# A change to a kernel

A Trainium2 kernel in raw Bass. Each change is traced through the code before it is run; then its result is given, and at the end why.

## The inputs

From the reference program:

~~~python
kernel_name = 'mk_decoder_postln_d2_seqx_r8_f0df78'
~~~

The reference program's inputs, by name, type and shape:

~~~text
x: float32 [8, 128, 512]
ctx_4096: float32 [8, 128, 512]
L0_attn_W_in: float32 [2048, 512]
L0_attn_conv_w: float32 [1024, 4]
L0_attn_conv_b: float32 [1024]
L0_attn_W_x: float32 [64, 1024]
L0_attn_W_dt: float32 [1024, 32]
L0_attn_b_dt: float32 [1024]
L0_attn_A_log: float32 [1024, 16]
L0_attn_D: float32 [1024]
L0_attn_W_out: float32 [512, 1024]
L0_ffn_qweight: int32 [512, 512]
L0_ffn_scales: float32 [512, 8]
L0_ffn_zeros: float32 [512, 8]
L0_ffn_lora_A: float32 [16, 512]
L0_ffn_lora_B: float32 [512, 16]
L0_ffn_bias: float32 [512]
L1_attn_Win: float32 [64, 512]
L1_attn_bin: float32 [64]
L1_attn_ln1_w: float32 [4, 64]
L1_attn_ln1_b: float32 [4, 64]
L1_attn_phz_re: float32 [4, 64]
L1_attn_phz_im: float32 [4, 64]
L1_attn_lc_re: float32 [4, 64]
L1_attn_lc_im: float32 [4, 64]
L1_attn_sc_lin: float32 [4, 64]
L1_attn_ln2_w: float32 [4, 64]
L1_attn_ln2_b: float32 [4, 64]
L1_attn_W1: float32 [4, 256, 64]
L1_attn_b1: float32 [4, 256]
L1_attn_W2: float32 [4, 64, 256]
L1_attn_b2: float32 [4, 64]
L1_attn_lnl_w: float32 [64]
L1_attn_lnl_b: float32 [64]
L1_attn_Wout: float32 [512, 64]
L1_attn_bout: float32 [512]
L1_xattn_Wq: float32 [512, 4096]
L1_xattn_bq: float32 [4096]
L1_xattn_Wkv: float32 [512, 2048]
L1_xattn_bkv: float32 [2048]
L1_xattn_Wo: float32 [4096, 512]
L1_xattn_bo: float32 [512]
L1_ffn_route_w: float32 [8, 512]
L1_ffn_A: float32 [8, 16, 512]
L1_ffn_Bw: float32 [8, 512, 16]
~~~

## The kernel

This version passes the check below. Parts that the changes do not touch are left out, as marked.

~~~python
from contextlib import ExitStack
import numpy as np
# ... lines 3 to 8 stand in the diff
ACT = mybir.ActivationFunctionType
AX = mybir.AxisListType
P = 128
B = 8
L = 128
D = 512
KD = D // P
HB = B // 2
HT = HB * L
# ... lines 18 to 20 left out
NG = 2
GS = NS // NG
RK = 32
# ... lines 24 to 29 stand in the diff
SQ = float(1.0 / np.sqrt(128.0))
_COLS = [("convw", MD * CV), ("convb", MD), ("bdt", MD), ("alog", MD * NS), ("dskip", MD),
         ("bq", NKV * GQ), ("bk", NKV), ("bv", NKV), ("ln1w", DEPTH), ("ln1b", DEPTH),
         ("ln2w", DEPTH), ("ln2b", DEPTH), ("lnlw", 1), ("lnlb", 1), ("b1", DEPTH * 2),
         ("pre", DEPTH), ("pim", DEPTH), ("lre", DEPTH), ("lim", DEPTH), ("ident", P),
# ... lines 35 to 84 left out
def decoder_kernel(nc, xT, xtok, ctxT, ctxtok, par, rows, four, win, wx, wdt, wout, qw, sc, ze,
                   loraA, loraBT, dwin, dw1, dw2, dwout, wq, wk, wv, wo, ra, bwT, out):
    scratch = nc.dram_tensor("bc_scratch", [2, 2 * NS, HT], F32, kind="Internal").ap()
    with ExitStack() as ctx:
        def sb(name, shape, dt=F32):
            return ctx.enter_context(nc.sbuf_tensor(name, shape, dt))
        names = {}
        def sem(name):
# ... lines 93 to 99 stand in the diff
        prm = sb("prm", [P, NPAR])
        row = sb("row", [P, NROW])
        amat = sb("amat", [P, MD * NS])
        lnst = sb("lnst", [P, B, 6])
        lnmv = sb("lnmv", [P, B, 2])
# ... lines 105 to 107 left out
        def pc(name):
            a, b = COL[name]
            return prm[:, a:b]
        def rw(name):
            a, b = ROW[name]
            return row[:, a:b]
# ... lines 114 to 119 stand in the diff
        conv = part(21, 2 * HT).rearrange("p (s n) -> p s n", s=2)
        ssmsq = part(26, HB * SSM)
        ssmn = part(27, HB * SSM).rearrange("p (b c) -> p b c", b=HB)
# ... lines 123 to 160 left out
        ctxT_sb = part(64, KD * B * L).rearrange("p (k n) -> p k n", k=KD)
# ... lines 162 to 165 left out
        x2T = part(112, KD * B * L).rearrange("p (k n) -> p k n", k=KD)
# ... lines 167 to 174 left out
        dys = part(152, 2 * HT).rearrange("p (h t) -> p h t", h=2)
        dz = part(156, 2 * HT).rearrange("p (h t) -> p h t", h=2)
        df = part(160, 2 * 2 * HT).rearrange("p (h k t) -> p h k t", h=2, k=2)
        dw1_sb = part(168, DEPTH * DFF, DIM).rearrange("p (l f) -> p l f", l=DEPTH)
        dw2_sb = part(104, DEPTH * 2 * DIM).rearrange("p (l k o) -> p l k o", l=DEPTH, k=2)
        dwin_sb = part(106, KD * DIM).rearrange("p (k o) -> p k o", k=KD)
        dwout_sb = part(107, D, DIM)
# ... lines 182 to 184 left out
        dve_ = sb("dve_", [P, B])
        drs = sb("drs", [P, B])
        KT = part(0, NKV * B * L).rearrange("p (g n) -> p g n", g=NKV)
        V = part(32, B * NKV * P).rearrange("p (b n) -> p b n", b=B)
# ... lines 189 to 200 stand in the diff
        ra_sb = part(0, KD * 136).rearrange("p (k n) -> p k n", k=KD)
        bw_sb = part(3, D)
        logits = part(6, 8)
# ... lines 204 to 207 left out
        wh = part(7, P)
        whT = part(8, P)
        ls = {n: sem(n) for n in (
# ... lines 211 to 219 stand in the diff
            "wout_done",
            "x_sum", "ln_ve", "ln_rs", "x_done",
            "kf_done", "qf_done", "qf_sb", "m12_done", "corr", "es_done", "corr_read", "ee_done", "wn_done",
            "vf_done", "vri_sb", "wT_done", "wT_sb", "wf_done", "m4_done", "xat_done",
            "lora_done", "weff_done", "xTt", "xT_sb", "xbias", "ffn_done",
# ... lines 225 to 231 stand in the diff
        S = type("S", (), ls)
        block = ctx.enter_context(nc.Block())
        def lnc(stage, b):
            return stage * B + b + 1
        @block.sync
        def _(sp):
            def load(dst, src, s):
                sp.dma_start(dst, src).then_inc(s, 16)
            load(prm[:, :], par, S.par_in)
            for h in range(2):
                if h:
                    sp.wait_ge(S.y_done, MD)
                load(xTh, xT[h], S.xT_in)
# ... lines 245 to 251 stand in the diff
                        load(wdt_sb, wdt, S.wx_in)
                        load(row[:, :], rows.partition_broadcast(P), S.row_in)
                        load(x_tok[:, :, :], xtok, S.xtok_in)
                sp.wait_ge(S.ssmT_sb, h + 1)
                sp.dma_start(scratch[h], ssmT[RK:SSM, :]).then_inc(S.bc_out, 16)
                sp.wait_ge(S.bc_out, 16 * (h + 1))
# ... lines 258 to 263 left out
                for m in range(MD):
                    sp.wait_ge(S.y_done, h * MD + m + 1)
# ... lines 266 to 274 left out
            for k in range(KD):
                if k:
                    sp.wait_ge(S.deq_done, k)
                load(qw_sb[:, 0, :], qw[k], S.qw_in)
            sp.wait_ge(S.weff_done, KD)
# ... lines 280 to 282 left out
            load(dw1_sb, dw1, S.dwt_in)
            load(wv_sb, wv, S.wv_in)
            for i in range(NKV):
                if i >= 2:
# ... lines 287 to 301 stand in the diff
            for b in range(B):
                sp.wait_ge(S.x_done, lnc(5, b))
                sp.dma_start(out[b], x_tok[:, b, :]).then_inc(S.stored, 16)
            sp.wait_ge(S.stored, 16 * B)
# ... lines 306 to 324 stand in the diff
                for b in range(HB):
                    for k in range(MD):
                        last = mm(bank[2][:, b * SSM:(b + 1) * SSM], u[:, k, b * L:(b + 1) * L], wx_sb[:, k, :],
# ... lines 328 to 353 left out
                for b in range(HB):
                    if b >= 2:
                        pe.wait_ge(S.x_sum, lnc(0, h * HB + b - 2))
# ... lines 357 to 360 left out
            def correlate(b):
                pe.wait_ge(S.ctxtok_in, 16)
                pe.wait_ge(S.four_in, 16)
                if b == 0:
                    pe.wait_ge(S.x_sum, lnc(0, B - 1))
# ... lines 366 to 369 left out
                mm(bank[2][:, :], fm["k_swap"], ctx_sb[:, b, :], start=True, stop=True).then_inc(S.kf_done, 1)
                pe.wait_ge(S.x_done, lnc(0, b))
                mm(bank[0][:, :], fm["q"], x_tok[:, b, :], start=True, stop=True).then_inc(S.qf_done, 1)
# ... lines 373 to 380 left out
            def aggregate(b):
# ... lines 382 to 384 left out
                mm(bank[6][:, :], fm["v_im"], ctx_sb[:, b, :], start=True, stop=True).then_inc(S.vf_done, 1)
# ... lines 386 to 392 left out
                mm(bank[6][:, :], fm["w_im"], wT, start=True, stop=True).then_inc(S.wf_done, 1)
                pe.wait_ge(S.m4_done, b + 1)
                if b >= 1:
                    pe.wait_ge(S.x_sum, lnc(1, b - 1))
# ... lines 397 to 404 left out
            def turn(stage, b, n, bk):
                pe.wait_ge(S.x_done, lnc(stage, b))
                if n >= 2:
                    pe.wait_ge(S.xT_sb, n - 1)
                for k in range(KD):
                    last = nc.tensor.transpose(bank[bk][:, k * P:(k + 1) * P], x_tok[:, b, k * P:(k + 1) * P], ident)
                last.then_inc(S.xTt, 1)
            pe.wait_ge(S.lora_in, 32)
            for k in range(KD):
                if k >= 1:
                    pe.wait_ge(S.weff_done, k)
                mm(bank[4][:, :], lora[:, 0, k * P:(k + 1) * P], lora[:, 1, :], start=True, stop=True).then_inc(S.lora_done, 1)
            turn(1, 0, 0, 0)
            for b in range(B):
                if b + 1 < B:
                    turn(1, b + 1, b + 1, (b + 1) % 2)
                pe.wait_ge(S.xT_sb, b + 1)
                pe.wait_ge(S.weff_done, KD)
                if b >= 2:
                    pe.wait_ge(S.x_sum, lnc(2, b - 2))
# ... lines 425 to 429 left out
            for b in range(B):
                if b + 1 < B:
                    turn(2, b + 1, B + b + 1, (b + 1) % 2)
                pe.wait_ge(S.xT_sb, B + b + 1)
                pe.wait_ge(S.dwt_in, 64)
                if b == 0:
                    pe.wait_ge(S.x_sum, lnc(2, B - 1))
                for k in range(KD):
                    last = mm(bank[4 + b // HB][:, (b % HB) * DIM:(b % HB + 1) * DIM],
                              x2T[:, k, b * L:(b + 1) * L], dwin_sb[:, k, :], start=(k == 0), stop=(k == KD - 1))
                if b % HB == HB - 1:
# ... lines 441 to 467 stand in the diff
                    pe.wait_ge(S.d_f, 2 * l + h + 1)
                    for b in range(HB):
                        for k in range(2):
# ... lines 471 to 476 stand in the diff
                    last = nc.tensor.transpose(bank[4 * h][0:DIM, b * L:(b + 1) * L], dyn[:, h, b, 0:DIM], ident)
                last.then_inc(S.d_tr, 1)
            for b in range(B):
                if b % HB == 0:
# ... lines 481 to 525 stand in the diff
            for s in range(NU * HB + 4):
                v, b = s // HB, s % HB
                if s < NU * HB:
                    pe.wait_ge(S.q_sb, (v + 1) * GQ)
                    if s >= 1:
                        pe.wait_ge(S.p_es, s)
                    gb = (v // NKV) * HB + b
                    for j in range(GQ):
# ... lines 534 to 539 stand in the diff
                    if s >= 2:
                        pe.wait_ge(S.t_sb, s - 1)
                    for j in range(GQ):
                        last = nc.tensor.transpose(bank[2][:, j * P:(j + 1) * P], pn[:, j * P:(j + 1) * P], ident)
                    last.then_inc(S.t_ps, 1)
                if 2 <= s <= NU * HB + 1:
                    r = s - 2
                    rv, rb = r // HB, r % HB
                    pe.wait_ge(S.t_sb, r + 1)
                    if r >= 1:
                        pe.wait_ge(S.o_sb, r)
                    mm(bank[3][:, :], V[:, (rv // NKV) * HB + rb, (rv % NKV) * P:(rv % NKV + 1) * P], pT[:, r % 2, :],
                       start=True, stop=True).then_inc(S.av_ps, 1)
                if s >= 4:
# ... lines 554 to 572 stand in the diff
                    last = mm(bank[2][:, 0:136], x2T[:, k, b * L:(b + 1) * L], ra_sb[:, k, :],
                              start=(k == 0), stop=(k == KD - 1))
                last.then_inc(S.r_ps, 1)
                pe.wait_ge(S.r_wh, b + 1)
                nc.tensor.transpose(bank[3][:, 0:P], wh, ident).then_inc(S.wh_ps, 1)
                pe.wait_ge(S.whT_done, b + 1)
                if b >= 2:
                    pe.wait_ge(S.x_sum, lnc(5, b - 2))
                if b == 0:
                    pe.wait_ge(S.x_sum, lnc(4, B - 1))
                mm(bank[4 + b % 2][:, :], whT, bw_sb, start=True, stop=True).then_inc(S.rf_ps, 1)
        @block.scalar
        def _(act):
            def av(o, i, f, **k):
                return nc.scalar.activation(o, i, f, **k)
# ... lines 588 to 591 left out
                act.wait_ge(S.act_chain, chain[0])
            act.wait_ge(S.par_in, 16)
# ... lines 594 to 599 stand in the diff
                    av(u[:, m, :], conv[:, m % 2, :], ACT.Silu).then_inc(S.u_done, 1)
# ... lines 601 to 607 stand in the diff
                            act.wait_ge(S.conv_done, h * MD + m - 1)
                        av(xpad[:, m % 2, :, CV - 1:], bank[m % 2][:, :].rearrange("p (b t) -> p b t", b=HB),
                           ACT.Identity).then_inc(S.in_evac, 1)
                        if m >= 1:
                            silu_u(m - 1)
                    else:
                        if m == MD:
                            silu_u(MD - 1)
                        av(g[:, m - MD, :], bank[m % 2][:, :], ACT.Silu).then_inc(S.in_evac, 1)
                act.wait_ge(S.ssm_done, h + 1)
                av(ssmsq, bank[2][:, 0:HB * SSM], ACT.Square).then_inc(S.ssm_sq, 1)
                act.wait_ge(S.ssmT_done, h + 1)
                av(ssmT[:, :], bank[3][0:SSM, :], ACT.Identity).then_inc(S.ssmT_sb, 1)
                for m in range(MD):
                    act.wait_ge(S.dt_proj, h * MD + m + 1)
                    av(dt[:, m, :], bank[4 + m % 2][:, :], ACT.Abs, bias=pc("bdt")[:, m:m + 1]).then_inc(S.dt_abs, 1)
                    av(sp_r[:, m, :], bank[4 + m % 2][:, :], ACT.Relu, bias=pc("bdt")[:, m:m + 1]).then_inc(S.dt_relu, 1)
                    act.wait_ge(S.dt_abs, h * MD + m + 1)
                    av(dt[:, m, :], dt[:, m, :], ACT.Exp, scale=-1.0).then_inc(S.dt_exp, 1)
                for m in range(MD):
                    act.wait_ge(S.dt_w, h * MD + m + 1)
                    av(sp_w[:, m, :], sp_w[:, m, :], ACT.Ln).then_inc(S.dt_ln, 1)
# ... lines 630 to 643 left out
            def spectra(b):
# ... lines 645 to 647 left out
                av(qf, bank[0][:, :], ACT.Identity).then_inc(S.qf_sb, 1)
            def weights(b):
                act.wait_ge(S.es_done, b + 1)
                av(ee, es, ACT.Exp).then_inc(S.ee_done, 1)
            def products(b):
# ... lines 653 to 656 left out
                av(vri[:, 1, :], bank[6][:, :], ACT.Identity).then_inc(S.vri_sb, 1)
                act.wait_ge(S.wT_done, b + 1)
                av(wT, bank[4][:, :], ACT.Identity).then_inc(S.wT_sb, 1)
            spectra(0)
            weights(0)
            for b in range(B):
                if b + 1 < B:
                    spectra(b + 1)
                products(b)
# ... lines 666 to 711 stand in the diff
                act.wait_ge(S.q_ps, v * GQ + j + 1)
                av(qT[:, v % 2, j, :], bank[0][:, :], ACT.Identity,
# ... lines 714 to 725 stand in the diff
                    if r >= 2:
                        act.wait_ge(S.av_ps, r - 1)
                    av(pT[:, r % 2, :], bank[2][:, :], ACT.Identity).then_inc(S.t_sb, 1)
                if s >= 2:
# ... lines 730 to 743 stand in the diff
                av(whT, bank[3][:, 0:P], ACT.Identity).then_inc(S.whT_done, 1)
        def rstd(pool, stage, b):
            pool.wait_ge(S.ln_ve, lnc(stage, b))
            nc.gpsimd.tensor_tensor(lnrs[:, b:b + 1], lnve[:, b:b + 1], halfneg[:, 0:1], ALU.pow).then_inc(S.ln_rs, 1)
        @block.gpsimd
        def _(pool):
            gp = nc.gpsimd
# ... lines 751 to 755 left out
            def pad(h):
                gp.memset(xpad[:, :, :, 0:CV - 1], 0.0).then_inc(S.pad_zero, 1)
            link(gp.memset(halfneg[:, :], -0.5))
# ... lines 759 to 768 stand in the diff
                for m in range(MD):
                    pool.wait_ge(S.dtu_done, h * MD + m + 1)
# ... lines 771 to 781 left out
            for k in range(KD):
# ... lines 783 to 785 left out
                gp.tensor_tensor(weff[:, k, :], weff[:, k, :], sz[:, 0, k, :], ALU.mult).then_inc(S.deq_done, 1)
# ... lines 787 to 791 left out
            def bias(b, n, name):
                pool.wait_ge(S.xTt, n + 1)
                gp.tensor_tensor(x_tok[:, b, :], x_tok[:, b, :], rw(name), ALU.add).then_inc(S.xbias, 1)
# ... lines 795 to 801 left out
            for i in range(2 * (2 * DEPTH + 1)):
                pool.wait_ge(S.d_ve, i + 1)
                h = i % 2
                gp.tensor_tensor(drs[:, h * HB:(h + 1) * HB], dve_[:, h * HB:(h + 1) * HB], halfneg[:, 0:HB],
# ... lines 806 to 815 stand in the diff
        def _(dve):
            v = nc.vector
# ... lines 818 to 822 left out
            def tables():
# ... lines 824 to 837 left out
                v.tensor_tensor(ssq, ta, tb, ALU.add).then_inc(S.tab_c, 1)
# ... lines 839 to 852 left out
                lo, hi = slice(0, DIM), slice(DIM, P)
# ... lines 854 to 861 left out
            def big_tables(a, b_, th):
# ... lines 863 to 883 left out
                v.tensor_tensor(dsc, rw("scl").rearrange("p (l o) -> p l o", l=DEPTH),
                                pc("twoI").unsqueeze(1).to_broadcast([P, DEPTH, DIM]), ALU.mult).then_inc(S.tab_done, 1)
                dve.wait_ge(S.tab_done, 1)
            def ln_a(stage, b, ps, ready, value):
                dve.wait_ge(ready, value)
                if stage == 0:
                    dve.wait_ge(S.xtok_in, 16)
                bias_n = {2: b + 1, 3: B + b + 1, 4: 2 * B + b + 1}.get(stage)
                if bias_n:
                    dve.wait_ge(S.xbias, bias_n)
                v.tensor_tensor(x_tok[:, b, :], x_tok[:, b, :], ps, ALU.add).then_inc(S.x_sum, 1)
                dve.wait_ge(S.x_sum, lnc(stage, b))
                link(v.bn_stats(lnst[:, b, :], x_tok[:, b, :]))
                link(v.bn_aggr(lnmv[:, b, :], lnst[:, b, :]))
                v.tensor_scalar(lnve[:, b:b + 1], lnmv[:, b, 1:2], 1e-5, None, ALU.add).then_inc(S.ln_ve, 1)
            def ln_b(stage, b):
                dve.wait_ge(S.ln_rs, lnc(stage, b))
                v.tensor_scalar(x_tok[:, b, :], x_tok[:, b, :], lnmv[:, b, 0:1], lnrs[:, b:b + 1],
                                ALU.subtract, ALU.mult).then_inc(S.x_done, 1)
            dve.wait_ge(S.par_in, 16)
            plc, a1, b1_, th1 = tables()
# ... lines 905 to 910 stand in the diff
                    if h * MD + m >= 2:
                        dve.wait_ge(S.u_done, h * MD + m - 1)
                    acc = conv[:, m % 2, :].rearrange("p (b t) -> p b t", b=HB)
                    w = pc("convw")[:, m * CV:(m + 1) * CV]
# ... lines 915 to 930 left out
                v.tensor_scalar(ms[:, :, 1:3], ss[:, :, 2:4], 1.0 / NS, 1e-6, ALU.mult, ALU.add).then_inc(S.ssm_ve, 1)
# ... lines 932 to 941 left out
                v.memset(psum[:, 0:2 * NG * HT].rearrange("p (c t) -> p c t", t=L)[:, :, 0:1], 0.0).then_inc(S.dA_zero, 1)
                for m in range(MD):
                    dve.wait_ge(S.dt_exp, h * MD + m + 1)
                    v.tensor_scalar(sp_w[:, m, :], dt[:, m, :], 1.0, None, ALU.add).then_inc(S.dt_w0, 1)
                    dve.wait_ge(S.dt_w0, h * MD + m + 1)
                    v.scalar_tensor_tensor(out=dt[:, m, :], in0=sp_w[:, m, :], scalar=1.0, in1=dt[:, m, :],
                                           op0=ALU.subtract, op1=ALU.subtract).then_inc(S.dt_w, 1)
                def step_size(m):
# ... lines 950 to 952 left out
                    v.tensor_tensor(dt[:, m, :], sp_r[:, m, :], dt[:, m, :], ALU.subtract).then_inc(S.dt_done, 1)
# ... lines 954 to 975 left out
                for m in range(MD):
                    for q in range(GS):
# ... lines 978 to 986 left out
                        v.tensor_tensor_scan(state, dA[:, i % 2, :, :].rearrange("p n t -> p (n t)"),
                                             bu[:, i % 2, :, :].rearrange("p n t -> p (n t)"), 0.0,
                                             ALU.mult, ALU.add).then_inc(S.scan_done, 1)
# ... lines 990 to 1006 left out
            def topk(b):
# ... lines 1008 to 1013 left out
                v.tensor_tensor(es.rearrange("p (t n) -> p t n", t=KD), cor.rearrange("p (t n) -> p t n", t=KD),
                                mx8.rearrange("p (t n) -> p t n", t=KD)[:, :, 0:1].to_broadcast([P, KD, P]),
                                ALU.subtract).then_inc(S.es_done, 1)
# ... lines 1017 to 1060 left out
            for k in range(KD):
                dve.wait_ge(S.lora_done, k + 1)
                dve.wait_ge(S.deq_done, k + 1)
                v.scalar_tensor_tensor(out=weff[:, k, :], in0=bank[4][:, :], scalar=1.0 / 16, in1=weff[:, k, :],
                                       op0=ALU.mult, op1=ALU.add).then_inc(S.weff_done, 1)
# ... lines 1066 to 1071 left out
            for h in range(2):
                dve.wait_ge(S.h0_done, h + 1)
                hs = slice(h * HB, (h + 1) * HB)
                v.tensor_tensor(dh[:, hs, :], bank[4 + h][:, 0:HB * DIM].rearrange("p (b c) -> p b c", b=HB),
                                rw("bin").unsqueeze(1).to_broadcast([P, HB, DIM]), ALU.add).then_inc(S.h0_read, 1)
            dve.wait_ge(S.h0_read, 2)
            def stats(h):
# ... lines 1079 to 1085 left out
                v.tensor_scalar(dve_[:, hs], dmv[:, hs, 1:2].rearrange("p b o -> p (b o)"), 1e-5, None,
                                ALU.add).then_inc(S.d_ve, 1)
# ... lines 1088 to 1098 left out
            for l in range(DEPTH):
# ... lines 1100 to 1113 left out
                for h in range(2):
                    hs = slice(h * HB, (h + 1) * HB)
                    dve.wait_ge(S.d_conv, 2 * l + h + 1)
                    v.tensor_tensor(dh[:, hs, :], dh[:, hs, :],
                                    bank[4 * h + 1][:, 0:HB * DIM].rearrange("p (b c) -> p b c", b=HB),
                                    ALU.add).then_inc(S.d_hread, 1)
# ... lines 1120 to 1123 left out
                for h in range(2):
# ... lines 1125 to 1129 left out
                    v.tensor_tensor(dh[:, hs, :], dh[:, hs, :],
                                    bank[4 * h + 1][:, 0:HB * DIM].rearrange("p (b c) -> p b c", b=HB),
                                    ALU.add).then_inc(S.d_f2read, 1)
                    dve.wait_ge(S.d_f2read, 2 * l + h + 1)
            for h in range(2):
                stats(h)
# ... lines 1136 to 1142 stand in the diff
            NU = 2 * NKV
            sh = [P, GQ, P]
            def soft_a(s):
                dve.wait_ge(S.s_ps, s + 1)
                ps = bank[1][:, :].rearrange("p (j m) -> p j m", j=GQ)
                link(v.tensor_reduce(amax[:, :], ps, AX.X, ALU.max))
                if s >= 2:
                    dve.wait_ge(S.p_norm, s - 1)
                v.tensor_tensor(pe_[:, s % 2, :].rearrange("p (j m) -> p j m", j=GQ), ps,
                                amax[:, :].unsqueeze(2).to_broadcast(sh), ALU.subtract).then_inc(S.p_es, 1)
            def soft_b(s):
                dve.wait_ge(S.p_exp, s + 1)
                pr = pe_[:, s % 2, :].rearrange("p (j m) -> p j m", j=GQ)
                link(v.tensor_reduce(asum[:, 0, :], pr, AX.X, ALU.add))
                link(v.reciprocal(ainv[:, :], asum[:, 0, :]))
                if s >= 1:
# ... lines 1159 to 1172 stand in the diff
                    if rv % NKV == NKV - 1:
                        b = (rv // NKV) * HB + rb
                        ln_a(4, b, bank[4 + rb][:, :], S.op_ps, r + 1)
# ... lines 1176 to 1252 left out
~~~

## The check

Each version is built for the chip and then run in the instruction-level simulator with its race detector on. The run must end, and the outputs must be finite and agree with the reference within bounds. A version can fail by a data race, a semaphore race, a deadlock, NaN or inf, wrong values, a read of memory that it has not written, or a refusal by the build. The simulator fills memory that was never written with NaN and refuses most reads of bytes that still belong to an earlier tile.

## Change 1, to the kernel above

~~~diff
--- before.py
+++ after.py
@@ -3,6 +3,7 @@
 import concourse.bass as bass
 from concourse import mybir
 F32 = mybir.dt.float32
+F32R = mybir.dt.float32r
 I32 = mybir.dt.int32
 U32 = mybir.dt.uint32
 ALU = mybir.AluOpType
@@ -24,6 +25,7 @@
 SSM = RK + 2 * NS
 CV = 4
 DEPTH, DIM, DFF = 4, 64, 256
+KVL = 8
 NKV, GQ = 8, 4
 TOPK = int(2 * np.log(L))
 BIG = 3.0e38
@@ -93,7 +95,13 @@
             names[name] = ctx.enter_context(nc.semaphore(name))
             return names[name]
         KB = 256
-        arena = sb("arena", [P, 172 * KB])
+        with nc.sbuf_tensor("arena", [P, 172 * KB], F32) as arena:
+            pass
+        with nc.sbuf_tensor("gap0", [P, 64 * KB], F32), nc.sbuf_tensor("x_split", [P, 16 * KB], F32R) as x_split, \
+                nc.sbuf_tensor("gap1", [P, 16 * KB], F32), nc.sbuf_tensor("o_split", [P, 12 * KB], F32R) as o_split, \
+                nc.sbuf_tensor("gap2", [P, 20 * KB], F32), nc.sbuf_tensor("w_split", [P, 44 * KB], F32R) as w_split:
+            pass
+        sb("arena_space", [P, 172 * KB])
         def part(at, size, parts=P):
             return arena[0:parts, int(at * KB):int(at * KB) + size]
         x_tok = sb("x_tok", [P, B, D])
@@ -114,6 +122,10 @@
         ident = pc("ident")
         psum = ctx.enter_context(nc.psum_tensor("psum", [P, 8 * 512], F32))
         bank = [psum[:, i * 512:(i + 1) * 512] for i in range(8)]
+        xs = x_split[:, :].rearrange("p (i k n) -> p i k n", i=2, k=KD)
+        osp = o_split[:, :].rearrange("p (i s n) -> p i s n", i=2, s=3)
+        wqs = w_split[:, 0:12 * KB].rearrange("p (i s n) -> p i s n", i=2, s=3)
+        wos = w_split[:, 12 * KB:44 * KB].rearrange("p (i s n) -> p i s n", i=2, s=8)
         xTh = part(0, KD * HT).rearrange("p (k n) -> p k n", k=KD)
         wring = part(8, 4 * 512).rearrange("p (s n) -> p s n", s=4)
         xpad = part(16, 2 * HB * (L + CV - 1)).rearrange("p (s b n) -> p s b n", s=2, b=HB)
@@ -189,12 +201,11 @@
         wk_sb = part(32, 2 * 512).rearrange("p (s n) -> p s n", s=2)
         wv_sb = part(80, KD * 1024).rearrange("p (k n) -> p k n", k=KD)
         qT = part(80, 2 * GQ * HT).rearrange("p (s j n) -> p s j n", s=2, j=GQ)
-        oT = part(96, 2 * GQ * HT).rearrange("p (s j n) -> p s j n", s=2, j=GQ)
-        wq_sb = part(128, 2 * GQ * 512).rearrange("p (s n) -> p s n", s=2)
-        wo_sb = part(144, 2 * GQ * D).rearrange("p (s j n) -> p s j n", s=2, j=GQ)
-        pe_ = part(160, 2 * 512).rearrange("p (s n) -> p s n", s=2)
-        pn = part(164, 512)
-        pT = part(166, 2 * 512).rearrange("p (s n) -> p s n", s=2)
+        pe_ = part(112, 2 * 512).rearrange("p (s n) -> p s n", s=2)
+        pn = part(116, 512)
+        pT = part(118, 2 * 512).rearrange("p (s n) -> p s n", s=2)
+        wq_sb = part(108, 2 * 512).rearrange("p (s n) -> p s n", s=2)
+        wo_sb = part(122, 3 * 512).rearrange("p (s n) -> p s n", s=3)
         amax = sb("amax", [P, 4])
         asum = sb("asum", [P, 2, 4])
         ainv = sb("ainv", [P, 4])
@@ -211,9 +222,10 @@
             "par_in", "row_in", "xtok_in", "wx_in", "xT_in", "w_in0", "w_in1", "w_in2", "w_in3",
             "bc_out", "b_in0", "b_in1", "b_in2", "b_in3", "c_in0", "c_in1", "c_in2", "c_in3", "wout_in",
             "ctxtok_in", "four_in", "ctxT_in", "sz_in", "qw_in", "lora_in", "dwt_in", "wk_in0", "wk_in1",
-            "wv_in", "wq_in0", "wq_in1", "wo_in0", "wo_in1", "ra_in", "stored",
+            "wv_in", "wq_in0", "wq_in1", "wo_in0", "wo_in1", "wo_in2", "ra_in", "stored",
             "dve_chain", "act_chain", "pool_chain",
             "pad_zero", "dA_zero", "amat_done", "deq_done",
+            "xs_hi", "xs_lo", "wi_hi", "wi_lo", "wq_hi", "wq_lo", "wo_hi", "wo_lo", "o_hi", "x4_hi", "x4_lo",
             "inproj", "in_evac", "conv_done", "u_done", "ssm_done", "ssm_sq", "ssm_ve", "ssm_rs", "ssm_norm",
             "ssmT_done", "ssmT_sb", "dt_proj", "dt_abs", "dt_exp", "dt_relu", "dt_w0", "dt_w", "dt_ln",
             "dt_done", "dtu_done", "dA_done", "bu_done", "scan_done", "prod_done", "ysum", "y_done",
@@ -225,7 +237,7 @@
             "tab_a", "tab_b", "tab_c", "tab_d", "tab_done",
             "h0_done", "h0_read", "d_ve", "d_rs", "d_yn", "d_tr", "d_ys", "d_z", "d_conv", "d_hread", "d_yT",
             "d_f1", "d_f", "d_f2", "d_f2read", "d_out",
-            "kv_ps", "kv_sb", "q_ps", "q_sb", "s_ps", "s_read", "p_es", "p_exp", "p_norm", "t_ps", "t_sb",
+            "kv_ps", "kv_sb", "q_ps", "q_sb", "s_ps", "p_es", "p_exp", "p_norm", "t_ps", "t_sb",
             "av_ps", "o_sb", "op_ps",
             "r_ps", "r_wh", "wh_ps", "whT_done", "rf_ps",
         )}
@@ -245,7 +257,7 @@
                 for m in range(16):
                     i = h * 16 + m
                     if m >= 4:
-                        sp.wait_ge(S.inproj, i - 3)
+                        sp.wait_ge(S.wi_lo, i - 3)
                     load(wring[:, i % 4, :], win[m], (S.w_in0, S.w_in1, S.w_in2, S.w_in3)[i % 4])
                     if i == 1:
                         load(wx_sb, wx, S.wx_in)
@@ -287,15 +299,19 @@
                     sp.wait_ge(S.kv_ps, 2 * (i - 1))
                 load(wk_sb[:, i % 2, :], wk[i], (S.wk_in0, S.wk_in1)[i % 2])
             sp.wait_ge(S.d_out, 2 * HB)
-            for i in range(-1, 2 * NKV):
-                if i + 1 < 2 * NKV:
-                    if i >= 1:
-                        sp.wait_ge(S.q_ps, i * GQ)
-                    load(wq_sb[:, (i + 1) % 2, :], wq[(i + 1) % NKV], (S.wq_in0, S.wq_in1)[(i + 1) % 2])
-                if i >= 0:
+            NT = 2 * NKV * GQ
+            AHEAD = 6
+            for i in range(NT + AHEAD):
+                if i < NT:
                     if i >= 2:
-                        sp.wait_ge(S.op_ps, (i - 1) * HB)
-                    load(wo_sb[:, i % 2, :, :], wo[i % NKV], (S.wo_in0, S.wo_in1)[i % 2])
+                        sp.wait_ge(S.wq_lo, i - 1)
+                    load(wq_sb[:, i % 2, :], wq[i // GQ % NKV, :, (i % GQ) * 512:(i % GQ + 1) * 512],
+                         (S.wq_in0, S.wq_in1)[i % 2])
+                o = i - AHEAD
+                if o >= 0:
+                    if o >= 3:
+                        sp.wait_ge(S.wo_lo, o - 2)
+                    load(wo_sb[:, o % 3, :], wo[o // GQ % NKV, :, o % GQ, :], (S.wo_in0, S.wo_in1, S.wo_in2)[o % 3])
             sp.wait_ge(S.s_ps, 2 * NKV * HB)
             load(ra_sb, ra, S.ra_in)
             load(bw_sb, bwT, S.ra_in)
@@ -306,19 +322,23 @@
         @block.tensor
         def _(pe):
             mm = nc.tensor.matmul
+            def mm3(o, l, r, start, stop):
+                mm(o, l[0], r[0], start=start, stop=False)
+                mm(o, l[0], r[1], start=False, stop=False)
+                return mm(o, l[1], r[0], start=False, stop=stop)
             for h in range(2):
                 for m in range(16):
                     i = h * 16 + m
-                    if m == 0:
-                        pe.wait_ge(S.xT_in, 16 * (h + 1))
-                    pe.wait_ge((S.w_in0, S.w_in1, S.w_in2, S.w_in3)[i % 4], 16 * (i // 4 + 1))
+                    pe.wait_ge(S.wi_lo, i + 1)
                     if i >= 2:
                         pe.wait_ge(S.in_evac, i - 1)
                     if h and m == 0:
                         pe.wait_ge(S.x_sum, lnc(0, HB - 1))
                     for k in range(KD):
-                        last = mm(bank[m % 2][:, :], wring[:, i % 4, k * P:(k + 1) * P], xTh[:, k, :],
-                                  start=(k == 0), stop=(k == KD - 1))
+                        if m == 0:
+                            pe.wait_ge(S.xs_lo, h * KD + k + 1)
+                        last = mm3(bank[m % 2][:, :], [osp[:, e, i % 3, k * P:(k + 1) * P] for e in range(2)],
+                                   [xs[:, e, k, :] for e in range(2)], start=(k == 0), stop=(k == KD - 1))
                     last.then_inc(S.inproj, 1)
                 pe.wait_ge(S.u_done, MD * (h + 1))
                 pe.wait_ge(S.wx_in, 32)
@@ -441,27 +461,51 @@
                     last.then_inc(S.h0_done, 1)
             pe.wait_ge(S.h0_read, 2)
             pe.wait_ge(S.tab_done, 1)
+            pe.wait_ge(S.ctxT_in, 16)
+            def keys_values(n):
+                if n >= 4 * NKV:
+                    return
+                if n >= 2:
+                    pe.wait_ge(S.kv_sb, n - 1)
+                o = bank[3 + 4 * (n % 2)][:, :]
+                if n < 2 * NKV:
+                    gi, h = n // 2, n % 2
+                    if h == 0:
+                        pe.wait_ge((S.wk_in0, S.wk_in1)[gi % 2], 16 * (gi // 2 + 1))
+                    for k in range(KD):
+                        last = mm(o, wk_sb[:, gi % 2, k * P:(k + 1) * P], ctxT_sb[:, k, h * HT:(h + 1) * HT],
+                                  start=(k == 0), stop=(k == KD - 1))
+                else:
+                    b, c = (n - 2 * NKV) // 2, n % 2
+                    pe.wait_ge(S.wv_in, 16)
+                    for k in range(KD):
+                        last = mm(o, ctxT_sb[:, k, b * L:(b + 1) * L], wv_sb[:, k, c * 512:(c + 1) * 512],
+                                  start=(k == 0), stop=(k == KD - 1))
+                last.then_inc(S.kv_ps, 1)
             for l in range(DEPTH):
                 for h in range(2):
                     pe.wait_ge(S.d_yn, 4 * l + h + 1)
                     for b in range(HB):
                         last = nc.tensor.transpose(bank[4 * h][:, b * L:(b + 1) * L], dyn[:, h, b, :], ident)
                     last.then_inc(S.d_tr, 1)
+                    keys_values(KVL * l + h)
                 for h in range(2):
                     pe.wait_ge(S.d_z, 2 * l + h + 1)
                     for b in range(HB):
                         last = mm(bank[4 * h + 1][:, b * DIM:(b + 1) * DIM], dz[:, h, b * L:(b + 1) * L], dsc[:, l, :],
                                   start=True, stop=True)
                     last.then_inc(S.d_conv, 1)
+                    keys_values(KVL * l + 2 + h)
                 for h in range(2):
                     pe.wait_ge(S.d_yn, 4 * l + 2 + h + 1)
                     for b in range(HB):
                         last = nc.tensor.transpose(bank[4 * h][0:DIM, b * L:(b + 1) * L], dyn[:, h, b, 0:DIM], ident)
                     last.then_inc(S.d_tr, 1)
+                    keys_values(KVL * l + 4 + h)
                 for h in range(2):
                     pe.wait_ge(S.d_yT, 2 * l + h + 1)
                     for k in range(2):
-                        last = mm(bank[4 * h + 2 + k][:, :], dw1_sb[:, l, k * P:(k + 1) * P], dys[0:DIM, h, :],
+                        last = mm(bank[4 * h + 2 * k][:, :], dw1_sb[:, l, k * P:(k + 1) * P], dys[0:DIM, h, :],
                                   start=True, stop=True)
                     last.then_inc(S.d_f1, 1)
                 for h in range(2):
@@ -471,6 +515,7 @@
                             last = mm(bank[4 * h + 1][:, b * DIM:(b + 1) * DIM], df[:, h, k, b * L:(b + 1) * L],
                                       dw2_sb[:, l, k, :], start=(k == 0), stop=(k == 1))
                     last.then_inc(S.d_f2, 1)
+                    keys_values(KVL * l + 6 + h)
             for h in range(2):
                 pe.wait_ge(S.d_yn, 4 * DEPTH + h + 1)
                 for b in range(HB):
@@ -481,45 +526,33 @@
                     pe.wait_ge(S.d_yT, 2 * DEPTH + b // HB + 1)
                 if b >= 2:
                     pe.wait_ge(S.x_sum, lnc(3, b - 2))
-                mm(bank[2 + b % 2][:, :], dys[0:DIM, b // HB, (b % HB) * L:(b % HB + 1) * L], dwout_sb,
+                mm(bank[2 + 4 * (b % 2)][:, :], dys[0:DIM, b // HB, (b % HB) * L:(b % HB + 1) * L], dwout_sb,
                    start=True, stop=True).then_inc(S.d_out, 1)
             pe.wait_ge(S.x_sum, lnc(3, B - 1))
-            pe.wait_ge(S.ctxT_in, 16)
-            n = 0
-            for gi in range(NKV):
-                pe.wait_ge((S.wk_in0, S.wk_in1)[gi % 2], 16 * (gi // 2 + 1))
-                for h in range(2):
-                    if n >= 2:
-                        pe.wait_ge(S.kv_sb, n - 1)
-                    for k in range(KD):
-                        last = mm(bank[2 + n % 2][:, :], wk_sb[:, gi % 2, k * P:(k + 1) * P],
-                                  ctxT_sb[:, k, h * HT:(h + 1) * HT], start=(k == 0), stop=(k == KD - 1))
-                    last.then_inc(S.kv_ps, 1)
-                    n += 1
-            pe.wait_ge(S.wv_in, 16)
-            for b in range(B):
-                for c in range(2):
-                    pe.wait_ge(S.kv_sb, n - 1)
-                    for k in range(KD):
-                        last = mm(bank[2 + n % 2][:, :], ctxT_sb[:, k, b * L:(b + 1) * L],
-                                  wv_sb[:, k, c * 512:(c + 1) * 512], start=(k == 0), stop=(k == KD - 1))
-                    last.then_inc(S.kv_ps, 1)
-                    n += 1
-            turn(3, 0, 2 * B, 0)
-            for b in range(1, B):
-                turn(3, b, 2 * B + b, b % 2)
-            pe.wait_ge(S.xT_sb, 3 * B)
-            pe.wait_ge(S.kv_sb, n)
+            pe.wait_ge(S.kv_sb, 4 * NKV)
             NU = 2 * NKV
+            def turn_half(h, b, bk):
+                gb = h * HB + b
+                pe.wait_ge(S.x_done, lnc(3, gb))
+                if b >= 2:
+                    pe.wait_ge(S.x4_lo, gb - 1)
+                for k in range(KD):
+                    last = nc.tensor.transpose(bank[bk][:, k * P:(k + 1) * P], x_tok[:, gb, k * P:(k + 1) * P], ident)
+                last.then_inc(S.xTt, 1)
+            for b in range(HB):
+                turn_half(0, b, b % 2)
             def query(v, j):
                 if v >= NU:
                     return
-                pe.wait_ge((S.wq_in0, S.wq_in1)[v % 2], 16 * (v // 2 + 1))
-                if v * GQ + j >= 1:
-                    pe.wait_ge(S.q_sb, v * GQ + j)
+                n = v * GQ + j
+                if v % NKV == 0 and j == 0:
+                    pe.wait_ge(S.x4_lo, (v // NKV + 1) * HB)
+                pe.wait_ge(S.wq_lo, n + 1)
+                if n >= 1:
+                    pe.wait_ge(S.q_sb, n)
                 for k in range(KD):
-                    last = mm(bank[0][:, :], wq_sb[:, v % 2, (j * KD + k) * P:(j * KD + k + 1) * P],
-                              x2T[:, k, (v // NKV) * HT:(v // NKV + 1) * HT], start=(k == 0), stop=(k == KD - 1))
+                    last = mm3(bank[0][:, :], [wqs[:, e, n % 3, k * P:(k + 1) * P] for e in range(2)],
+                               [xs[:, e, k, :] for e in range(2)], start=(k == 0), stop=(k == KD - 1))
                 last.then_inc(S.q_ps, 1)
             for j in range(GQ):
                 query(0, j)
@@ -534,6 +567,11 @@
                         last = mm(bank[1][:, j * P:(j + 1) * P], qT[:, v % 2, j, b * L:(b + 1) * L],
                                   KT[:, v % NKV, gb * L:(gb + 1) * L], start=True, stop=True)
                     last.then_inc(S.s_ps, 1)
+                    if s == (NKV - 1) * HB:
+                        for i in range(HB):
+                            if i == 0:
+                                pe.wait_ge(S.t_sb, s - 1)
+                            turn_half(1, i, (2, 0)[i % 2])
                     query(v + 1, b)
                 if 1 <= s <= NU * HB:
                     pe.wait_ge(S.p_norm, s)
@@ -554,19 +592,20 @@
                     r = s - 4
                     rv, rb = r // HB, r % HB
                     pe.wait_ge(S.o_sb, r + 1)
-                    pe.wait_ge((S.wo_in0, S.wo_in1)[rv % 2], 16 * (rv // 2 + 1))
                     if rv == NKV:
                         pe.wait_ge(S.x_sum, lnc(4, rb))
                     for j in range(GQ):
-                        last = mm(bank[4 + rb][:, :], oT[:, rv % 2, j, rb * L:(rb + 1) * L], wo_sb[:, rv % 2, j, :],
-                                  start=(rv % NKV == 0 and j == 0), stop=(rv % NKV == NKV - 1 and j == GQ - 1))
+                        pe.wait_ge(S.wo_lo, rv * GQ + j + 1)
+                        last = mm3(bank[4 + rb][:, :], [osp[:, e, r % 3, j * P:(j + 1) * P] for e in range(2)],
+                                   [wos[:, e, (rv * GQ + j) % 8, :] for e in range(2)],
+                                   start=(rv % NKV == 0 and j == 0), stop=(rv % NKV == NKV - 1 and j == GQ - 1))
                     last.then_inc(S.op_ps, 1)
             pe.wait_ge(S.ra_in, 32)
-            turn(4, 0, 3 * B, 0)
+            turn(4, 0, 2 * B, 0)
             for b in range(B):
                 if b + 1 < B:
-                    turn(4, b + 1, 3 * B + b + 1, (b + 1) % 2)
-                pe.wait_ge(S.xT_sb, 3 * B + b + 1)
+                    turn(4, b + 1, 2 * B + b + 1, (b + 1) % 2)
+                pe.wait_ge(S.xT_sb, 2 * B + b + 1)
                 if b >= 1:
                     pe.wait_ge(S.r_wh, b)
                 for k in range(KD):
@@ -594,6 +633,13 @@
             av(amat[:, :], pc("alog"), ACT.Exp).then_inc(S.amat_done, 1)
             act.wait_ge(S.tab_a, 1)
             av(tsm[:, 8, :], tsm[:, 7, :], ACT.Tanh).then_inc(S.tab_b, 1)
+            def split_in(i):
+                if i >= 32:
+                    return
+                act.wait_ge((S.w_in0, S.w_in1, S.w_in2, S.w_in3)[i % 4], 16 * (i // 4 + 1))
+                if i >= 3:
+                    act.wait_ge(S.inproj, i - 2)
+                av(osp[:, 0, i % 3, :], wring[:, i % 4, :], ACT.Identity).then_inc(S.wi_hi, 1)
             for h in range(2):
                 def silu_u(m):
                     act.wait_ge(S.conv_done, h * MD + m + 1)
@@ -601,7 +647,15 @@
                 if h:
                     act.wait_ge(S.y_done, MD)
                     act.wait_ge(S.wout_done, HB)
+                act.wait_ge(S.xT_in, 16 * (h + 1))
+                for k in range(KD):
+                    if k == 1:
+                        split_in(h * 16)
+                    av(xs[:, 0, k, :], xTh[:, k, :], ACT.Identity).then_inc(S.xs_hi, 1)
+                split_in(h * 16 + 1)
                 for m in range(16):
+                    if m + 2 < 16:
+                        split_in(h * 16 + m + 2)
                     act.wait_ge(S.inproj, h * 16 + m + 1)
                     if m < MD:
                         if m >= 2:
@@ -666,46 +720,72 @@
                 if b + 1 < B:
                     weights(b + 1)
             def turned(b, n, bk):
-                act.wait_ge(S.xTt, n + 1)
+                act.wait_ge(S.xTt, n + 1 if n < 2 * B else n + B + 1)
                 av(x2T[:, :, b * L:(b + 1) * L], bank[bk][:, :].rearrange("p (k t) -> p k t", k=KD),
                    ACT.Identity).then_inc(S.xT_sb, 1)
             for b in range(B):
                 turned(b, b, b % 2)
             for b in range(B):
                 turned(b, B + b, b % 2)
+            def keys_values(n):
+                if n >= 4 * NKV:
+                    return
+                act.wait_ge(S.kv_ps, n + 1)
+                o = bank[3 + 4 * (n % 2)][:, :]
+                if n < 2 * NKV:
+                    av(KT[:, n // 2, (n % 2) * HT:(n % 2 + 1) * HT], o, ACT.Identity,
+                       bias=pc("bk")[:, n // 2:n // 2 + 1]).then_inc(S.kv_sb, 1)
+                else:
+                    b, c = (n - 2 * NKV) // 2, n % 2
+                    av(V[:, b, c * 512:(c + 1) * 512], o, ACT.Identity).then_inc(S.kv_sb, 1)
             for l in range(DEPTH + 1):
                 if l < DEPTH:
                     for h in range(2):
                         act.wait_ge(S.d_tr, 4 * l + h + 1)
                         av(dys[:, h, :], bank[4 * h][:, :], ACT.Silu, scale=pc("ln1w")[:, l:l + 1],
                            bias=pc("ln1b")[:, l:l + 1]).then_inc(S.d_ys, 1)
+                        keys_values(KVL * l + h)
+                    for h in range(2):
+                        keys_values(KVL * l + 2 + h)
                 wn_, bn_ = (pc("ln2w")[0:DIM, l:l + 1], pc("ln2b")[0:DIM, l:l + 1]) if l < DEPTH else \
                     (pc("lnlw")[0:DIM, :], pc("lnlb")[0:DIM, :])
                 for h in range(2):
                     act.wait_ge(S.d_tr, 4 * l + (2 if l < DEPTH else 0) + h + 1)
                     av(dys[0:DIM, h, :], bank[4 * h][0:DIM, :], ACT.Identity, scale=wn_, bias=bn_).then_inc(S.d_yT, 1)
+                    if l < DEPTH:
+                        keys_values(KVL * l + 4 + h)
                 if l < DEPTH:
                     for h in range(2):
                         act.wait_ge(S.d_f1, 2 * l + h + 1)
                         for k in range(2):
-                            last = av(df[:, h, k, :], bank[4 * h + 2 + k][:, :], ACT.Silu,
+                            last = av(df[:, h, k, :], bank[4 * h + 2 * k][:, :], ACT.Silu,
                                       bias=pc("b1")[:, 2 * l + k:2 * l + k + 1])
                         last.then_inc(S.d_f, 1)
-            n = 0
-            for gi in range(NKV):
-                for h in range(2):
-                    act.wait_ge(S.kv_ps, n + 1)
-                    av(KT[:, gi, h * HT:(h + 1) * HT], bank[2 + n % 2][:, :], ACT.Identity,
-                       bias=pc("bk")[:, gi:gi + 1]).then_inc(S.kv_sb, 1)
-                    n += 1
-            for b in range(B):
-                for c in range(2):
-                    act.wait_ge(S.kv_ps, n + 1)
-                    av(V[:, b, c * 512:(c + 1) * 512], bank[2 + n % 2][:, :], ACT.Identity).then_inc(S.kv_sb, 1)
-                    n += 1
-            for b in range(B):
-                turned(b, 2 * B + b, b % 2)
+                    for h in range(2):
+                        keys_values(KVL * l + 6 + h)
             NU = 2 * NKV
+            def split_q(n):
+                if n < NU * GQ:
+                    act.wait_ge((S.wq_in0, S.wq_in1)[n % 2], 16 * (n // 2 + 1))
+                    if n >= 3:
+                        act.wait_ge(S.q_ps, n - 2)
+                    av(wqs[:, 0, n % 3, :], wq_sb[:, n % 2, :], ACT.Identity).then_inc(S.wq_hi, 1)
+            def split_o(n):
+                act.wait_ge((S.wo_in0, S.wo_in1, S.wo_in2)[n % 3], 16 * (n // 3 + 1))
+                if n >= 8:
+                    act.wait_ge(S.op_ps, (n // GQ - 1) * HB)
+                av(wos[:, 0, n % 8, :], wo_sb[:, n % 3, :], ACT.Identity).then_inc(S.wo_hi, 1)
+            def turned_half(h, b, bk):
+                gb = h * HB + b
+                act.wait_ge(S.xTt, 2 * B + gb + 1)
+                if h and b == 0:
+                    act.wait_ge(S.q_ps, NKV * GQ)
+                av(xs[:, 0, :, b * L:(b + 1) * L], bank[bk][:, :].rearrange("p (k t) -> p k t", k=KD),
+                   ACT.Identity).then_inc(S.x4_hi, 1)
+            for j in range(3):
+                split_q(j)
+            for b in range(HB):
+                turned_half(0, b, b % 2)
             def query_out(v, j):
                 if v >= NU:
                     return
@@ -714,12 +794,18 @@
                    bias=pc("bq")[:, (v % NKV) * GQ + j:(v % NKV) * GQ + j + 1]).then_inc(S.q_sb, 1)
             for j in range(GQ):
                 query_out(0, j)
+                split_q(j + 3)
             for s in range(NU * HB + 2):
                 v, b = s // HB, s % HB
                 if s < NU * HB:
                     act.wait_ge(S.p_es, s + 1)
                     av(pe_[:, s % 2, :], pe_[:, s % 2, :], ACT.Exp, scale=SQ).then_inc(S.p_exp, 1)
+                    if s == (NKV - 1) * HB:
+                        for i in range(HB):
+                            turned_half(1, i, (2, 0)[i % 2])
                     query_out(v + 1, b)
+                    split_q((v + 1) * GQ + b + 3)
+                    split_o(s)
                 if 1 <= s <= NU * HB:
                     r = s - 1
                     act.wait_ge(S.t_ps, r + 1)
@@ -730,14 +816,14 @@
                     r = s - 2
                     rv, rb = r // HB, r % HB
                     act.wait_ge(S.av_ps, r + 1)
-                    if rv >= 2:
-                        act.wait_ge(S.op_ps, (rv - 2) * HB + rb + 1)
-                    av(oT[:, rv % 2, :, rb * L:(rb + 1) * L], bank[3][:, :].rearrange("p (j t) -> p j t", j=GQ),
-                       ACT.Identity, bias=pc("bv")[:, rv % NKV:rv % NKV + 1]).then_inc(S.o_sb, 1)
-            turned(0, 3 * B, 0)
+                    if r >= 3:
+                        act.wait_ge(S.op_ps, r - 2)
+                    av(osp[:, 0, r % 3, :], bank[3][:, :], ACT.Identity,
+                       bias=pc("bv")[:, rv % NKV:rv % NKV + 1]).then_inc(S.o_hi, 1)
+            turned(0, 2 * B, 0)
             for b in range(B):
                 if b + 1 < B:
-                    turned(b + 1, 3 * B + b + 1, (b + 1) % 2)
+                    turned(b + 1, 2 * B + b + 1, (b + 1) % 2)
                 act.wait_ge(S.wh_ps, b + 1)
                 if b >= 1:
                     act.wait_ge(S.rf_ps, b)
@@ -759,10 +845,16 @@
             pad(0)
             pool.wait_ge(S.tab_c, 1)
             gp.tensor_tensor(tsm[:, 5, :], tsm[:, 4, :], halfneg[:, 0:DEPTH], ALU.pow).then_inc(S.tab_d, 1)
+            def rest_of(out_, whole, hi, ready, value, done):
+                pool.wait_ge(ready, value)
+                gp.tensor_tensor(out_, whole, hi.bitcast(F32), ALU.subtract).then_inc(done, 1)
             for h in range(2):
                 if h:
                     pool.wait_ge(S.y_done, MD)
                     pad(1)
+                for m in range(16):
+                    i = h * 16 + m
+                    rest_of(osp[:, 1, i % 3, :], wring[:, i % 4, :], osp[:, 0, i % 3, :], S.wi_hi, i + 1, S.wi_lo)
                 pool.wait_ge(S.ssm_ve, h + 1)
                 gp.tensor_tensor(ssm_rs[:, 0:3 * HB], ssm_ms[:, 0:3 * HB], halfneg[:, 0:3 * HB],
                                  ALU.pow).then_inc(S.ssm_rs, 1)
@@ -806,10 +898,25 @@
                                  ALU.pow).then_inc(S.d_rs, 1)
             for b in range(B):
                 rstd(pool, 3, b)
-            for b in range(B):
+            def rest_q(n):
+                if n < 2 * NKV * GQ:
+                    rest_of(wqs[:, 1, n % 3, :], wq_sb[:, n % 2, :], wqs[:, 0, n % 3, :], S.wq_hi, n + 1, S.wq_lo)
+            for n in range(3):
+                rest_q(n)
+            for b in range(HB):
                 bias(b, 2 * B + b, "bo")
-            for b in range(B):
-                rstd(pool, 4, b)
+            for n in range(3, 7):
+                rest_q(n)
+            for s in range(2 * NKV * HB + 4):
+                if s < 2 * NKV * HB:
+                    rest_q(s + 7)
+                    rest_of(wos[:, 1, s % 8, :], wo_sb[:, s % 3, :], wos[:, 0, s % 8, :], S.wo_hi, s + 1, S.wo_lo)
+                if s == (NKV - 1) * HB:
+                    for b in range(HB, B):
+                        bias(b, 2 * B + b, "bo")
+                u, b = (s - 4) // HB, (s - 4) % HB
+                if u % NKV == NKV - 1 and s >= 4:
+                    rstd(pool, 4, (u // NKV) * HB + b)
             for b in range(B):
                 rstd(pool, 5, b)
         @block.vector
@@ -905,6 +1012,10 @@
             dve.wait_ge(S.amat_done, 1)
             link(v.tensor_scalar(amat[:, :], amat[:, :], -1.0, None, ALU.mult))
             for h in range(2):
+                for k in range(KD):
+                    dve.wait_ge(S.xs_hi, h * KD + k + 1)
+                    v.tensor_tensor(xs[:, 1, k, :], xTh[:, k, :], xs[:, 0, k, :].bitcast(F32),
+                                    ALU.subtract).then_inc(S.xs_lo, 1)
                 dve.wait_ge(S.pad_zero, h + 1)
                 for m in range(MD):
                     dve.wait_ge(S.in_evac, h * 16 + m + 1)
@@ -1136,7 +1247,7 @@
             for h in range(2):
                 norm(4 * DEPTH + h + 1, h, 1, 4 * DEPTH)
             for b in range(B):
-                ln_a(3, b, bank[2 + b % 2][:, :], S.d_out, b + 1)
+                ln_a(3, b, bank[2 + 4 * (b % 2)][:, :], S.d_out, b + 1)
                 if b >= 1:
                     ln_b(3, b - 1)
             ln_b(3, B - 1)
@@ -1159,14 +1270,28 @@
                     dve.wait_ge(S.t_ps, s)
                 v.tensor_tensor(pn.rearrange("p (j m) -> p j m", j=GQ), pr, ainv[:, :].unsqueeze(2).to_broadcast(sh),
                                 ALU.mult).then_inc(S.p_norm, 1)
-            def attn_ln(rb):
-                pass
-            def soft_read(s):
-                pass
+            def x_rest(h, b, bk):
+                dve.wait_ge(S.x4_hi, h * HB + b + 1)
+                o = slice(b * L, (b + 1) * L)
+                v.tensor_tensor(xs[:, 1, :, o], bank[bk][:, :].rearrange("p (k t) -> p k t", k=KD),
+                                xs[:, 0, :, o].bitcast(F32), ALU.subtract).then_inc(S.x4_lo, 1)
+            def o_rest(r):
+                dve.wait_ge(S.o_hi, r + 1)
+                u = r // HB % NKV
+                v.scalar_tensor_tensor(out=osp[:, 1, r % 3, :], in0=bank[3][:, :], scalar=pc("bv")[:, u:u + 1],
+                                       in1=osp[:, 0, r % 3, :].bitcast(F32), op0=ALU.add,
+                                       op1=ALU.subtract).then_inc(S.o_sb, 1)
+            for b in range(HB):
+                x_rest(0, b, b % 2)
             for s in range(NU * HB + 4):
                 if s < NU * HB:
                     soft_a(s)
+                    if s == (NKV - 1) * HB:
+                        for b in range(HB):
+                            x_rest(1, b, (2, 0)[b % 2])
                     soft_b(s)
+                if 2 <= s <= NU * HB + 1:
+                    o_rest(s - 2)
                 if s >= 4:
                     r = s - 4
                     rv, rb = r // HB, r % HB
~~~

### Trace

1. The diff, hunk by hunk.
 - F32R and KVL = 8 are added.
 - The arena is allocated and released, then overlaid with x_split, o_split and w_split; `arena_space` holds the bytes.
 - Views xs, osp, wqs and wos are added. wq_sb, wo_sb, pe_, pn and pT move; oT goes.
 - Semaphores are added for the hi/lo halves and `wo_in2`; `s_read` goes.
 - SP: wring waits on wi_lo; the wq/wo loads become 64 slices each.
 - PE: `mm3`; the in-projection uses splits; keys_values (banks 3, 7) is interleaved in the DEPTH loop; F1 uses banks 4h and 4h+2; d_out uses banks 2 and 6; turn_half, query and the output projection change.
 - ACT: split_in, keys_values, split_q, split_o, turned_half and o_hi.
 - Pool: rest_of, and the biases and rstd are moved.
 - DVE: xs_lo, x_rest, o_rest and the bank of ln_a(3).

2. Overlay arithmetic, in KiB: gap0 64, x_split 64..80, gap1 80..96, o_split 96..108, gap2 108..128, w_split 128..172. The sum is 172, the arena's size. xs needs 2·4·512 words = 16 KiB, osp 12, wqs 12 and wos 32, so all fit. SBUF growth is nil.

3. Moved views: wq_sb 108..112, pe_ 112..116, pn 116..118, pT 118..122, wo_sb 122..128 do not overlap each other. dwout_sb is 107..109, so wq_sb slot 0 hits it. SP waits `S.d_out, 2 * HB` first, when all eight dwout products are complete. x2T (112..128) was last read by the dwin products, which lie before d_out. Closed.

4. In-projection ring. Does a slot get overwritten early? SP load i waits wi_lo i-3, so Pool has read slot i-4, and ACT read it before (wi_hi precedes). osp slot i%3: ACT waits `S.inproj, i - 2`, so product i-3 is complete; Pool writes its half after wi_hi i+1, hence later. PE waits wi_lo i+1. Trips: i=0 and 1 are free; i=2 at m=0 is free; i=3 at m=1 needs inproj 1; i=15 at m=13 needs 13. All are met before ACT waits for inproj m+1, so no cycle. At h=1, i=16 needs inproj 14, long past.

5. xs in that phase: PE waits xs_lo h·4+k+1, DVE waits xs_hi, and ACT writes hi after xT_in. At h=1 ACT has waited for inproj 16, so PE's reads are over, and y_done plus wout_done come first. Hidden views may share 64..80 or 96..108 in the selective-scan phase; lines 123–160 are left out and nothing printed shows a clash.

6. Operands: rest_of runs on GPSIMD with SBUF only, as the Trainium skill's PSUM page demands of that engine. x_rest and o_rest have one PSUM tensor input each, in1 being SBUF. Every matmul operand in `mm3` is F32R on both sides, written by an engine under the F32R view. hi·hi + hi·lo + lo·hi starts only the first product of a group, since `start` goes to the first call alone.

7. keys_values order: n = 8l + {0,1},{2,3},{4,5},{6,7} on both PE and ACT, up to 31; 32 calls equal 4·NKV. From n=2, PE waits kv_sb n-1, so the bank's previous content is out. ACT's kv(2) waits behind PE's conv, which needs d_z from d_ys; ACT has issued both dys by then. ACT's kv(6) follows both d_f, which PE's F2 needs. No cycle.

8. Banks there: d work uses 0, 1, 2, 4, 5, 6. F1 k=0 now writes bank 4h after `S.d_yT`, when ACT has read the transpose; the next layer's transpose follows the d_f wait. Banks 3 and 7 are free of d work. d_out's banks 2 and 6 were read by ACT before d_f.

9. KT (0..32) and V (32..64) are now written while the d layers run. Does V hit wk_sb (32..36)? V starts at n=16, after kv_ps 17, so all key products have read wk. Printed d buffers (dys, dz, df, dw1, dw2, dwin, dwout) lie at 104 and above. The placements of dh and dyn are left out. ctxT_sb is 64..80: PE waits kv_sb 32 before turn_half, so xs overwrites it after its last read.

10. Query weights: SP load i waits wq_lo i-1 (slot i%2). ACT split_q(n) waits q_ps n-2 (slot n%3). At ACT trip s it does n = s+7, needing q_ps s+5; PE's query at trip s is n = s+4, which gives it. s=0: n=7 needs q_ps 5, query n=4 at PE s=0. s=56: n=63; then none.

11. Output weights: split_o(n) waits op_ps (n//4-1)·4. For n=8 that is 4, all four batches of unit 0, the slot's last readers. n=63: op_ps 56, unit 13, right for n-8=55. PE trip 4v needs wo_lo 4v, made at ACT trip 4v-1. SP issues wo(s) at i=s+6, before wq(s+7), the order in which ACT can progress. Closed.

12. Second half at s=28. PE: q_sb 32 at the top covers bank 0, t_sb 27 covers bank 2 (r=26). turn_half i=2 waits x4_lo 5 and i=3 waits 6, each the release of its bank. query n=32 waits x4_lo 8, which also covers bank 2 for the next pn transpose. ACT's xs overwrite waits q_ps 32. DVE runs x_rest between soft_a(28) and soft_b(28); it needs only ACT and PE work already reachable.

13. o path: bank 3 is read by ACT, then by DVE after o_hi; PE's next product waits o_sb r. osp r%3 waits op_ps r-2. ACT trip s needs PE's op of trip s-1, which needs o_rest(s-5); no cycle. Units: rv=8 at s=36 waits x_sum lnc(4,0), made at DVE trip 32.

14. Counters: xTt reaches 2B+gb+1, and stage 4 uses 3B+b+1; `turned` adds B for n≥2B. xT_sb counts 2B+b+1. xbias runs 2B+1..3B in order of b. Pool's bias at 28 waits on turn_half only.

15. Final x2T writes over pe_, pT and wo_sb come after PE has waited p_norm 64 and wo_lo 64, then xTt.

16. Forecast: no fault follows from the printed lines. The riskiest new access is xs's overwrite mid-attention, closed by `act.wait_ge(S.q_ps, NKV * GQ)`; the leftover doubt is hidden placements and the release-and-overlay allocation. A pass is expected.

Verdict before the run: it passes the check (chance of passing: 75 in 100).

### Result

The version passed the check.

## Why change 1 passed

A near version deadlocked:

~~~text
DeadlockException: Deadlock detected!
simulate(): machine quiescent with 61 timeline(s) still parked — deadlock:
  core 0 I-11113: parked on SemWait { wait: SyncWait { sync_type: semaphore, id: 232, ant_name: Some("s_ps"), wait_mode: sem_ge_imm, wait_value: Some(1), wait_reg: None }, receive_overhead_ns: 7 }
  core 0 I-217: parked on SemWait { wait: SyncWait { sync_type: semaphore, id: 150, ant_name: Some("wo_lo"), wait_mode: sem_ge_imm, wait_value: Some(1), wait_reg: None }, receive_overhead_ns: 0 }
[cut]
~~~

From that version to this one:

~~~diff
--- before.py
+++ after.py
@@ -301,12 +301,16 @@
             sp.wait_ge(S.d_out, 2 * HB)
             NT = 2 * NKV * GQ
-            for i in range(NT):
-                if i >= 2:
-                    sp.wait_ge(S.wq_lo, i - 1)
-                load(wq_sb[:, i % 2, :], wq[i // GQ % NKV, :, (i % GQ) * 512:(i % GQ + 1) * 512],
-                     (S.wq_in0, S.wq_in1)[i % 2])
-                if i >= 3:
-                    sp.wait_ge(S.wo_lo, i - 2)
-                load(wo_sb[:, i % 3, :], wo[i // GQ % NKV, :, i % GQ, :], (S.wo_in0, S.wo_in1, S.wo_in2)[i % 3])
+            AHEAD = 6
+            for i in range(NT + AHEAD):
+                if i < NT:
+                    if i >= 2:
+                        sp.wait_ge(S.wq_lo, i - 1)
+                    load(wq_sb[:, i % 2, :], wq[i // GQ % NKV, :, (i % GQ) * 512:(i % GQ + 1) * 512],
+                         (S.wq_in0, S.wq_in1)[i % 2])
+                o = i - AHEAD
+                if o >= 0:
+                    if o >= 3:
+                        sp.wait_ge(S.wo_lo, o - 2)
+                    load(wo_sb[:, o % 3, :], wo[o // GQ % NKV, :, o % GQ, :], (S.wo_in0, S.wo_in1, S.wo_in2)[o % 3])
             sp.wait_ge(S.s_ps, 2 * NKV * HB)
             load(ra_sb, ra, S.ra_in)
~~~

SP executes its waits in program order, so a `wo_lo` wait placed before a wq load withholds that load. This placement is visible in the code.

ACT's prologue runs `query_out(0, j)` and then `split_q(j + 3)`, taking slices 3 to 6. Trip 0 adds `split_q` of slice 7 before `split_o(0)`, the source of `wo_lo` 1. So slices 0 to 7 must be loadable before SP waits for `wo_lo` 1.

In the near version, SP at i=3 loads wq slice 3 and then meets `sp.wait_ge(S.wo_lo, i - 2)`, that is 1. Slice 4 is never issued. ACT likely stops in `split_q(4)` with `q_sb` at 2; PE needs 4 before its first score. The message shows both ends: a wait for `wo_lo` 1, likely SP's, and one for `s_ps` 1, likely DVE's `soft_a(0)`.

Here `o = i - AHEAD` with `AHEAD = 6` puts that wait at i=9, after slices 0 to 9. Loading slice 9 needs `wq_lo` 8, which is slice 7, at trip 0. In general, the wait for `wo_lo` o-2 needs trip o-3, which uses wq slice o+4, and slice o+6 is already issued. By count, an AHEAD below 4 would close the cycle again.

On a chip. No chip run of this version is shown, and a pass in the simulator leaves that open.

The trace in hindsight. Step 11 holds the deciding order: "SP issues wo(s) at i=s+6, before wq(s+7)". It says ACT can progress but does not run the start: slices 3 to 6 in the prologue, slice 7 in trip 0, against the first `wo_lo` wait at i=9. Step 10 supplies n = s+7, which recounts correctly, as do `q_ps` 61 for n=63 and `op_ps` 56 in step 11. Step 16 ranks the `xs` overwrite as riskiest; the near run shows that SP's load order was at least as delicate. Steps 5, 9 and 16 left doubts on unprinted placements and on the released, overlaid allocation; the pass settles these for the checker only.

To carry over. When one in-order queue feeds two load rings, count how many items of the first ring the consumer takes before it first frees a slot of the second. All of those loads must precede the queue's first wait on that release.
